# A change to a kernel

A Trainium2 kernel in raw Bass. Each change is traced through the code before it is run; then its result is given, and at the end why.

## The inputs

From the reference program:

~~~python
kernel_name = 'mk_seq_postln_d1_jaxref_r4_f06ab0'
_drawn_inputs = setup_inputs
def setup_inputs(seed: int=0):
    np.random.seed(seed)
    _w = jnp.asarray
    def _L0_attn_setup():
        import jax, jax.numpy as jnp
        import numpy as np
        D_MODEL = 256
        D_STATE = 128
        BATCH = 16
        SEQ = 512
        LN_EPS = 1e-05
        key = jax.random.key(seed)
        ks = jax.random.split(key, 4)
        x = jax.random.normal(ks[0], (BATCH, SEQ, D_MODEL), dtype=jnp.float32)
        A = jax.random.normal(ks[1], (D_STATE, D_STATE), dtype=jnp.float32) * 0.01
        B = jax.random.normal(ks[2], (D_STATE, D_MODEL), dtype=jnp.float32) * 0.01
        C = jax.random.normal(ks[3], (D_MODEL, D_STATE), dtype=jnp.float32) * 0.01
        D = jnp.ones((D_MODEL,), dtype=jnp.float32)
        gamma = jnp.ones((D_MODEL,), dtype=jnp.float32)
        beta = jnp.zeros((D_MODEL,), dtype=jnp.float32)
        return {'x': x, 'A': A, 'B': B, 'C': C, 'D': D, 'gamma': gamma, 'beta': beta}
    _L0_attn_in = _L0_attn_setup()
    def _L0_ffn_setup():
        import jax, jax.numpy as jnp
        import numpy as np
        B, S, H = (2, 1024, 256)
        I = 128
        E = 8
        TOPK = 2
        NGROUP = 2
        TOPK_GROUP = 1
        ROUTED_SCALE = 1.0
        def _silu(x):
            return x * jax.nn.sigmoid(x)
        key = jax.random.key(seed)
        ks = jax.random.split(key, 9)
        def w(k, shape, s=0.05):
            return jax.random.normal(k, shape, dtype=jnp.float32) * s
        return {'hidden_states': jax.random.normal(ks[0], (B, S, H), dtype=jnp.float32), 'router_weight': w(ks[1], (E, H)), 'correction_bias': w(ks[2], (E,)), 'w_gate': w(ks[3], (E, H, I)), 'w_up': w(ks[4], (E, H, I)), 'w_down': w(ks[5], (E, I, H)), 'sw_gate': w(ks[6], (H, I)), 'sw_up': w(ks[7], (H, I)), 'sw_down': w(ks[8], (I, H))}
    _L0_ffn_in = _L0_ffn_setup()
    _d = {'L0_attn_x': _L0_attn_in['x'], 'L0_attn_A': _L0_attn_in['A'], 'L0_attn_B': _L0_attn_in['B'], 'L0_attn_C': _L0_attn_in['C'], 'L0_attn_D': _L0_attn_in['D'], 'L0_attn_gamma': _L0_attn_in['gamma'], 'L0_attn_beta': _L0_attn_in['beta'], 'L0_ffn_router_weight': _L0_ffn_in['router_weight'], 'L0_ffn_correction_bias': _L0_ffn_in['correction_bias'], 'L0_ffn_w_gate': _L0_ffn_in['w_gate'], 'L0_ffn_w_up': _L0_ffn_in['w_up'], 'L0_ffn_w_down': _L0_ffn_in['w_down'], 'L0_ffn_sw_gate': _L0_ffn_in['sw_gate'], 'L0_ffn_sw_up': _L0_ffn_in['sw_up'], 'L0_ffn_sw_down': _L0_ffn_in['sw_down']}
    _x0 = _d['L0_attn_x']
    _d['L0_attn_x'] = jax.random.normal(jax.random.fold_in(jax.random.key(seed), 1), (2, 2048, 256), dtype=_x0.dtype)
    del _x0
    return _d
def setup_inputs(seed=0):
    import zlib
    import numpy as np
    out = dict(_drawn_inputs(seed))
    spreads = {'L0_attn_D': (1.0, 0.2), 'L0_attn_gamma': (1.0, 0.2), 'L0_attn_beta': (0.0, 0.1)}
    factors = {'L0_attn_A': 8.0, 'L0_attn_B': 6.224, 'L0_attn_C': 5.965}
    for name, (base, spread) in spreads.items():
        noise = np.random.default_rng([zlib.crc32(name.encode()), seed]).standard_normal(out[name].shape)
        drawn = base * np.exp(spread * noise) if base else spread * noise
        out[name] = jnp.asarray(drawn.astype(out[name].dtype))
    for name, factor in factors.items():
        out[name] = (out[name] * factor).astype(out[name].dtype)
    return out
~~~

## The kernel

This version passes the check below. Parts that the changes do not touch are left out, as marked.

~~~python
from contextlib import ExitStack
import concourse.bass as bass
from concourse import mybir
ALU = mybir.AluOpType
ACT = mybir.ActivationFunctionType
F32 = mybir.dt.float32
F16 = mybir.dt.float16
I32 = mybir.dt.int32
AX_X = mybir.AxisListType.X
RMAX = bass.bass_isa.ReduceOp.max
P = 128
LN_EPS = 1e-5
MET = 2.0 ** -20
def ssm_moe_kernel(nc, x, A, B, C, D, gamma, beta, router_weight, correction_bias,
                   w_gate, w_up, w_down, sw_gate, sw_up, sw_down, comb_dram, out):
    NB, S, DM = x.shape
    NS = A.shape[0]
    E, _, I = w_gate.shape
    KT = DM // P
    L = NB * S // P
    NCH = P // NB
    WARM = 4
    T4 = 4
    G = L // T4
    GT = T4 * P
    E1 = E + 1
    EPG = E // 2
    assert NS == P and I == P and DM == 2 * P and L % (2 * T4) == 0
    XS = 2.0 ** 11
    WTOP = 14
    with ExitStack() as ctx:
        def sb(name, shape, dt=F32):
            return ctx.enter_context(nc.sbuf_tensor(name, shape, dt))
        def sem(name):
            return ctx.enter_context(nc.semaphore(name))
# ... lines 36 to 38 left out
        states = sb("states", [P, L, P])
# ... lines 40 to 51 left out
        AT = sb("AT", [P, NS])
        BT = sb("BT", [P, KT, NS])
        CT = sb("CT", [P, KT, P])
# ... lines 55 to 79 left out
        comb_all = late[:, 7 * GT:(7 + E) * GT].rearrange("p (e t) -> p e t", e=E)
        x2 = wg[:, :, :, :].rearrange("p e k i -> p (e k i)")[:, 0:2 * T4 * DM].rearrange("p (a t d) -> p a t d", a=2, t=T4)
        y1 = wu[:, :, :, :].rearrange("p e k i -> p (e k i)")[:, 0:T4 * DM].rearrange("p (t d) -> p t d", t=T4)
        z2 = wd[:, :, :].rearrange("p e d -> p (e d)")[:, 0:T4 * DM].rearrange("p (t d) -> p t d", t=T4)
        st = sb("st", [P, 3, T4, 6])
        mv = sb("mv", [P, 3, T4, 2])
# ... lines 86 to 88 left out
        eps = sb("eps", [P, T4])
        x2T = sb("x2T", [P, 2, 2, KT, GT], F16)
        th = sb("th", [P, T4, E])
        score = sb("score", [P, T4, E])
        choice = sb("choice", [P, T4, E])
        more, both = sb("more", [P, T4, E // 2]), sb("both", [P, T4, E // 2])
        top, across, mask, total = (sb(n, [P, T4, 2]) for n in ("top", "across", "mask", "total"))
        ahead, level = sb("ahead", [P, T4, E, E]), sb("level", [P, T4, E, E])
        lower = sb("lower", [P, E, E])
        rank, kept = sb("rank", [P, T4, E]), sb("kept", [P, T4, E])
        h16 = sb("h16", [P, 3, 2, GT], F16)
        comb = sb("comb", [P, T4, E])
        combT = sb("combT", [E, GT])
        bank = [ctx.enter_context(nc.psum_tensor(f"bank{i}", [P, 512], F32)) for i in range(8)]
        ps_scan = bank[4:6]
        ps_xT, ps_mats = bank[0:4], bank[6:8]
        ps_g, ps_u, ps_y = bank[0:2], bank[2:4], bank[4:6]
        ps_comb, ps_misc = bank[6], bank[7]
        x_in = [sem(f"x_in{i}") for i in range(L // T4)]
        x_rest = sem("x_rest")
        AB_in, Cr_in, D_in, vecs_in = sem("AB_in"), sem("Cr_in"), sem("D_in"), sem("vecs_in")
        w_in = [sem(f"w_in{i}") for i in range(3)]
        const_step, consts = sem("const_step"), sem("consts")
        AB_turned, AB_done, Cr_turned, Cr_done = sem("AB_turned"), sem("AB_done"), sem("Cr_turned"), sem("Cr_done")
        xT_turned, xT_first, xT_done = sem("xT_turned"), sem("xT_first"), sem("xT_done")
        seed_clear, scan_mm, scan_tanh = sem("seed_clear"), sem("scan_mm"), sem("scan_tanh")
        met_step, met_part, met_all, met_known = sem("met_step"), sem("met_part"), sem("met_all"), sem("met_known")
        fb_mm, fb_tanh, fb_kept = sem("fb_mm"), sem("fb_tanh"), sem("fb_kept")
        skip_done, res_done = sem("skip_done"), sem("res_done")
        wmax_part, wmax_known, wstep, weights_ready = sem("wmax_part"), sem("wmax_known"), sem("wstep"), sem("weights_ready")
        w_high = [sem(f"w_high{i}") for i in range(5)]
        def ahead_sems(prefix):
            names = ("c_done y1_done st1_done mv1_done scaled1 z1_done st2_done mv2_done x2_ready "
                     "rstd1_ready rstd2_ready x2_turned x2_high x2_low logits_done th_done choice_step route_step").split()
            return {name: sem(prefix + name) for name in names}
        main, again = ahead_sems(""), ahead_sems("again_")
        again_up, again_rstd_step = sem("again_up"), sem("again_rstd_step")
        states_high, states_low, rstd_step, rstd3_ready = sem("states_high"), sem("states_low"), sem("rstd_step"), sem("rstd3_ready")
# ... lines 127 to 135 left out
        out_dram = out.rearrange("b s d -> (b s) d").rearrange("(p l) d -> p l d", l=L)
        chunks = [L // T4 - 1] + list(range(L // T4 - 1))
        pairs = [c * T4 // 2 + j for c in chunks for j in range(T4 // 2)]
        WEIGHT_LOADS = [
            (w_gate.rearrange("e (k p) i -> p (e k) i", p=P), wg[:, 1:E1, :, :].rearrange("p e k i -> p (e k) i"),
             sw_gate.rearrange("(k p) i -> p k i", p=P), wg[:, 0, :, :]),
            (w_up.rearrange("e (k p) i -> p (e k) i", p=P), wu[:, 1:E1, :, :].rearrange("p e k i -> p (e k) i"),
             sw_up.rearrange("(k p) i -> p k i", p=P), wu[:, 0, :, :]),
            (w_down.rearrange("e i d -> i e d"), wd[:, 1:E1, :], sw_down, wd[:, 0, :])]
        NVEC = 3
        FIRST = 2
        HALVES = 2 * (len(pairs) - FIRST)
        PE_AT = {1: (0, 0), 2: (0, 1), 4: (1, 0), 5: (1, 1), 16: (4, 0), 17: (4, 1), 20: (5, 0), 21: (5, 1),
                 24: (6, 0), 25: (6, 1)}
        ACT_AT = {18: 5, 22: 6, 26: 7}
        UP_FROM = 26
        WHOLE = 2
        NUP = 2 * 3 * KT
        CHOICE_STEPS, STEPS = 10, 6
        block = ctx.enter_context(nc.Block())
        @block.sync
        def _(sp):
            def load_x(n):
                parts = [(0, 2, x_in[chunks[n]]), (2, 4, x_rest)] if n == 0 else [(0, 4, x_in[chunks[n]])]
                for t0, t1, arrived in parts:
                    part = slice(chunks[n] * T4 + t0, chunks[n] * T4 + t1)
                    sp.dma_start(xres[:, part, :], x_dram[:, part, :]).then_inc(arrived, 16)
            def load_weights(i):
                routed, to_routed, shared, to_shared = WEIGHT_LOADS[i]
                sp.dma_start(to_routed, routed).then_inc(w_in[i], 16)
                sp.dma_start(to_shared, shared).then_inc(w_in[i], 16)
# ... lines 167 to 185 left out
            def send(tile, count):
                sp.wait_ge(out_ready, tile + count)
                sp.dma_start(out_dram[:, bass.ds(tile, count), :], xskip[:, bass.ds(tile, count), :]).then_inc(out_sent, 16)
            def spread_comb(g):
                sp.wait_ge(combT_ready, g + 1)
                there = comb_dram[:, bass.ds(g * GT, GT)]
                sp.dma_start(there, combT[:, :]).then_inc(comb_written, 16)
                sp.wait_ge(comb_written, (g + 1) * 16)
                for e in range(E):
                    if not isinstance(g, int):
                        sp.wait_ge(h_done, (g - 1) * E + (e + 1))
                    sp.dma_start(comb_all[:, e, :], comb_dram[e, bass.ds(g * GT, GT)].partition_broadcast(P)
                                 ).then_inc(comb_in[e], 16)
# ... lines 199 to 206 left out
        def _(pe):
# ... lines 208 to 210 left out
            for k in range(KT):
                last = pe.transpose(ps_mats[0][:, (k + 1) * P:(k + 2) * P], B_sb[:, k * P:(k + 1) * P], ident[:, :])
            last.then_inc(AB_turned, 1)
            def turn_Cr():
                pe.wait_ge(Cr_in, 16 * 2)
                for k in range(KT):
                    pe.transpose(ps_mats[1][:, k * P:(k + 1) * P], C_sb[:, k, :], ident[:, :])
                for k in range(KT):
                    last = pe.transpose(ps_mats[1][:, KT * P + k * E:KT * P + (k + 1) * E], rw_sb[:, k * P:(k + 1) * P],
                                        ident[0:E, 0:E])
                last.then_inc(Cr_turned, 1)
            def turn_x(n, k):
                pair = pairs[n]
                pe.wait_ge(x_rest if n == 1 else x_in[pair * 2 // T4], 16)
                for j in range(2):
                    last = pe.transpose(ps_xT[(2 * n + k) % 4][:, j * P:(j + 1) * P],
                                        xres[:, pair * 2 + j, k * P:(k + 1) * P], ident[:, :])
                last.then_inc(xT_turned, 1)
            def drive(s, tile):
                if s % 2 == 0 and s < 2 * FIRST:
                    pe.wait_ge(xT_first, s + 2)
                elif s % 2 == 0 and s < L:
                    pe.wait_ge(xT_done, s - 2 * FIRST + 2)
                for k in range(KT):
                    pe.matmul(ps_scan[s % 2][:, 0:P], BT[:, k, :], xT[:, k, tile, :], start=(k == 0), stop=False)
            def scan_step(s, tiles, before):
                if s:
                    pe.wait_ge(scan_tanh, s)
                pe.matmul(ps_scan[s % 2][:, 0:P], AT[:, :], before, start=False, stop=True).then_inc(scan_mm, 1)
                if s + 1 < len(tiles):
                    drive(s + 1, tiles[s + 1])
# ... lines 242 to 249 left out
            for s in range(WARM + L):
# ... lines 251 to 253 left out
                if s == WARM:
                    turn_Cr()
            def piece(e, g, par, sems, halves=(0, 1)):
                for half in halves:
                    if e in (0, 1):
                        if half == 0 and e == 1:
                            pe.wait_ge(sems["y1_done"], g * 2 + 1)
                        elif half == 0 and (not isinstance(g, int) or g):
                            pe.wait_ge(sems["th_done"], g)
                        elif half == 0:
                            pe.wait_ge(Cr_done, 2)
                        dst = ps_misc[:, half * DM:(half + 1) * DM]
                        t = 2 * e + half
                        if isinstance(g, int) and g < WHOLE:
                            last = pe.matmul(dst, states[:, g * T4 + t, :], CT[:, :, :].rearrange("p k d -> p (k d)"),
                                             start=True, stop=True)
                        else:
                            pe.wait_ge(states_low, g - WHOLE + 1)
                            for m, (ps, pc) in enumerate(((0, 0), (0, 1), (1, 0))):
                                last = pe.matmul(dst, states16[:, ps, t, :], C16[:, pc, :, :].rearrange("p k d -> p (k d)"),
                                                 start=(m == 0), stop=(m == 2))
                        last.then_inc(sems["c_done"], 1)
                    elif e in (4, 5):
                        if half == 0 and e == 4:
                            pe.wait_ge(sems["x2_ready"], g * T4 + 2)
                        elif half == 0:
                            pe.wait_ge(sems["x2_low"], g * 2 + 1)
                        for j in range(2):
                            pe.transpose(ps_misc[:, (half * 2 + j) * P:(half * 2 + j + 1) * P],
                                         x2[:, par, 2 * (e - 4) + j, half * P:(half + 1) * P],
                                         ident[:, :]).then_inc(sems["x2_turned"], 1)
                    elif e == 6:
                        if half == 0:
                            pe.wait_ge(sems["x2_low"], g * 2 + 2)
                        for t in (2 * half, 2 * half + 1):
                            n = 0
                            for px, pw in ((0, 0), (0, 1), (1, 0)):
                                for k in range(KT):
                                    last = pe.matmul(ps_misc[:, t * E:(t + 1) * E], x2T[:, par, px, k, t * P:(t + 1) * P],
                                                     rw16[:, pw, k, :], start=(n == 0), stop=(n == 3 * KT - 1))
                                    n += 1
                            last.then_inc(sems["logits_done"], 1)
            def up_products(e, par, b, of=range(NUP)):
                for n in of:
                    ps, w = ((ps_g[b], wg16), (ps_u[b], wu16))[n // (NUP // 2)]
                    m = n % (NUP // 2)
                    pw, px = ((0, 0), (0, 1), (1, 0))[m % 3]
                    last = pe.matmul(ps[:, :], w[:, pw, e, m // 3, :], x2T[:, par, px, m // 3, :],
                                     start=(m == 0), stop=(m == NUP // 2 - 1))
                return last
            def up(g, e, par, b):
                n = g * E1 + e
                if not isinstance(n, int) or n >= 2:
                    pe.wait_ge(gu_done, n - 1)
                if e == 0:
                    pe.wait_ge(main["x2_low"], g * 2 + 2)
                up_products(e, par, b).then_inc(up_done, 1)
            def early_up(n):
                last = up_products(n // NUP, 0, n // NUP, of=(n % NUP,))
                if n % NUP == NUP - 1:
                    last.then_inc(up_done, 1)
            n_up = 0
            for i in range(L):
                s = WARM + L + i
                scan_step(s, tiles, seeds if i == 0 else states[:, i - 1, :])
                if i in PE_AT:
                    e, half = PE_AT[i]
                    piece(e, 0, 0, main, halves=(half,))
                if i == UP_FROM:
                    pe.wait_ge(weights_ready, 5)
                if i >= UP_FROM:
                    for n in (n_up, n_up + 1):
                        early_up(n)
                    n_up += 2
            for n in range(n_up, 2 * NUP):
                early_up(n)
            pe.wait_ge(met_known, 1)
            runs_met = pe.value_load(met[0:1, 0:1], min_val=0, max_val=1)
            with pe.If(runs_met == 0):
                with pe.Fori(0, NCH) as c:
                    with pe.Fori(0, L // 2) as l:
                        for j in range(2):
                            for k in range(KT):
                                pe.matmul(ps_scan[j][:, 0:NB], BT[:, k, :],
                                                 xT[:, k, l * 2 + j, :].rearrange("p (b c) -> p c b", b=NB)[:, c, :],
                                                 start=(k == 0), stop=False)
                            pe.wait_ge(fb_tanh, c * L + l * 2 + (j + 1))
                            pe.matmul(ps_scan[j][:, 0:NB], AT[:, :], fb_state[:, 1 - j, :],
                                      start=False, stop=True).then_inc(fb_mm, 1)
                pe.wait_ge(fb_kept, NCH * L)
                for e in range(E1):
                    piece(e, 0, 0, again)
                for e in range(2):
                    up_products(e, 0, e).then_inc(again_up, 1)
                pe.wait_ge(again["route_step"], STEPS)
            def turn_comb(g):
                pe.wait_ge(main["route_step"], (g + 1) * STEPS)
                if not isinstance(g, int) or g:
                    pe.wait_ge(combT_ready, g)
                for t in range(T4):
                    last = pe.transpose(ps_comb[0:E, t * P:(t + 1) * P], comb[:, t, :], ident[:, :])
                last.then_inc(comb_turned, 1)
            def down_product(e, t, m, start=False):
                ph, pw = ((0, 0), (0, 1), (1, 0))[m]
                return pe.matmul(ps_y[t // 2][:, (t % 2) * DM:(t % 2 + 1) * DM],
                                 h16[:, e % 3, ph, t * P:(t + 1) * P], wd16[:, pw, e, :],
                                 start=start, stop=(e == E1 - 1 and m == 2), skip_group_check=True)
            def down(g, e):
                pe.wait_ge(h_low, g * E1 + (e + 1))
                if e == 0 and (not isinstance(g, int) or g):
                    pe.wait_ge(z2_done, 2 * g)
                for t in range(T4):
                    for m in range(3):
                        last = down_product(e, t, m, start=(e == 0 and t % 2 == 0 and m == 0))
                last.then_inc(down_done, 1)
            def group(g, par, first=False, final=False):
                for e in range(E1):
                    b = (par + e) % 2
                    if e < E1 - 1:
                        if e or not first:
                            up(g, e + 1, par, 1 - b)
                    elif not final:
                        up(g + 1, 0, 1 - par, 1 - b)
                        turn_comb(g + 1)
                    if e:
                        down(g, e - 1)
                    elif not first:
                        down(g - 1, E1 - 1)
                    if not final:
                        piece(e, g + 1, 1 - par, main)
            turn_comb(0)
            group(0, 0, first=True)
            group(1, 1)
            with pe.Fori(1, G // 2 - 1) as two:
                group(two * 2, 0)
                group(two * 2 + 1, 1)
            group(G - 2, 0)
            group(G - 1, 1, final=True)
            pe.wait_ge(h_high, G * E1)
            for t in range(T4):
                for m in range(2):
                    down_product(E1 - 1, t, m)
            pe.wait_ge(h_low, G * E1)
            for t in range(T4):
                down_product(E1 - 1, t, 2).then_inc(last_down, 1)
        @block.scalar
        def _(act):
            def piece(e, g, par, sems):
                if e in (5, 6):
                    half = e - 5
                    act.wait_ge(sems["x2_turned"], g * 8 + 4 * (half + 1))
                    nc.scalar.activation(
                        x2T[:, par, 0, :, half * 2 * P:(half + 1) * 2 * P],
                        ps_misc[:, :].rearrange("p (k t) -> p k t", k=KT), ACT.Copy, scale=XS).then_inc(sems["x2_high"], 1)
                elif e == 7:
                    act.wait_ge(sems["logits_done"], (g + 1) * T4)
                    if not isinstance(g, int) or g:
                        act.wait_ge(sems["choice_step"], g * CHOICE_STEPS)
                    nc.scalar.activation(th[:, :, :], ps_misc[:, 0:T4 * E].rearrange("p (t e) -> p t e", t=T4),
                                         ACT.Tanh, scale=l_un[:, 0:1]).then_inc(sems["th_done"], 1)
            act.wait_ge(seed_clear, 1)
            nc.scalar.activation(act_warm[:, :], seed[:, 0, 0:1], ACT.Silu)
            def step(s, dst):
                act.wait_ge(scan_mm, s + 1)
                nc.scalar.activation(dst, ps_scan[s % 2][:, 0:P], ACT.Tanh).then_inc(scan_tanh, 1)
            for s in range(WARM + L):
                if s in (WARM - 1, WARM + L - 1):
# ... lines 421 to 449 left out
            def silu(g, e, b):
                n = g * E1 + e
                act.wait_ge(up_done, n + 1)
                if not isinstance(n, int) or n >= 2:
                    act.wait_ge(gu_done, n - 1)
                nc.scalar.activation(sg[:, b, :], ps_g[b][:, :], ACT.Silu, scale=g_un[:, 0:1]).then_inc(silu_done, 1)
            def high(g, e, b):
                n = g * E1 + e
                if e:
                    act.wait_ge(h_done, g * E + e)
                else:
                    act.wait_ge(gu_done, n + 1)
                if not isinstance(n, int) or n >= 3:
                    act.wait_ge(down_done, n - 2)
                nc.scalar.activation(h16[:, e % 3, 0, :], h[:, b, :], ACT.Copy).then_inc(h_high, 1)
            def copy_comb(g):
                act.wait_ge(comb_turned, g + 1)
                if not isinstance(g, int) or g:
                    act.wait_ge(comb_written, g * 16)
                nc.scalar.activation(combT[:, :], ps_comb[0:E, 0:GT], ACT.Copy).then_inc(combT_ready, 1)
            def group(g, par, first=False, final=False):
                for e in range(E1):
                    silu(g, e, (par + e) % 2)
                    if e == 0 and first:
                        copy_comb(0)
                    if e == 0 and not first and not final:
                        act.wait_ge(main["c_done"], (g + 1) * T4)
                        nc.scalar.activation(states16[:, 0, :, :], states[:, bass.ds((g + 1) * T4, T4), :],
                                             ACT.Copy, scale=XS).then_inc(states_high, 1)
                    if e == 7 and not final:
                        piece(e, g + 1, 1 - par, main)
                    elif e == 8 and not final:
                        copy_comb(g + 1)
                    high(g, e, (par + e) % 2)
                    if e < 7 and not final:
                        piece(e, g + 1, 1 - par, main)
# ... lines 486 to 493 left out
        def _(dve):
# ... lines 495 to 497 left out
            nc.vector.tensor_copy(AT[:, :], ps_mats[0][:, 0:P])
            nc.vector.tensor_copy(BT[:, :, :].rearrange("p k n -> p (k n)"), ps_mats[0][:, P:(KT + 1) * P]).then_inc(AB_done, 1)
            UN = 2.0 ** -WTOP / XS
            HS = 2.0 ** 15 / (DM * DM * 4)
            WEIGHTS = [
# ... lines 503 to 507 left out
            def greatest(i):
                nc.vector.tensor_reduce(wmax[:, i:i + 1], WEIGHTS[i][1], AX_X, ALU.max,
                                        apply_absolute_value=True).then_inc(wmax_part, 1)
            def scales():
                dve.wait_ge(wmax_known, 1)
# ... lines 513 to 527 left out
            def split(i):
                _, flat, parts = WEIGHTS[i]
                nc.vector.tensor_scalar(parts[:, 0, :], flat, wscale[:, i:i + 1], None, ALU.mult).then_inc(w_high[i], 1)
                dve.wait_ge(w_high[i], 1)
                nc.vector.scalar_tensor_tensor(parts[:, 1, :], flat, wscale[:, i:i + 1], parts[:, 0, :],
                                               ALU.mult, ALU.subtract).then_inc(weights_ready, 1)
            for n in range(FIRST):
                for k in range(KT):
                    dve.wait_ge(xT_turned, 2 * n + k + 1)
                    nc.vector.tensor_copy(xT[:, k, pairs[n] * 2:pairs[n] * 2 + 2, :].rearrange("p j c -> p (j c)"),
                                          ps_xT[2 * n + k][:, 0:2 * P]).then_inc(xT_first, 1)
            dve.wait_ge(Cr_turned, 1)
            nc.vector.tensor_copy(rwT[:, :, :].rearrange("p k n -> p (k n)"),
                                  ps_mats[1][:, KT * P:KT * P + KT * E]).then_inc(Cr_done, 1)
            nc.vector.tensor_copy(CT[:, :, :].rearrange("p k n -> p (k n)"),
                                  ps_mats[1][:, 0:KT * P]).then_inc(Cr_done, 1)
            dve.wait_ge(Cr_done, 2)
            greatest(2)
            greatest(4)
            for i in (0, 1, 3):
                dve.wait_ge(w_in[min(i, 2)], 16 * 2)
                greatest(i)
            scales()
            for i in (0, 1, 3, 2):
                split(i)
            def stats(k, g, src, st_sem, mv_sem, t0, t1):
                for t in range(t0, t1):
                    nc.vector.bn_stats(st[:, k, t, :], src(t)).then_inc(st_sem, 1)
                dve.wait_ge(st_sem, g * T4 + t1)
                nc.vector.memset(carrier[:, :], 0.0)
                for t in range(t0, t1):
                    nc.vector.bn_aggr(mv[:, k, t, :], st[:, k, t, :]).then_inc(mv_sem, 1)
            def piece(e, g, par, sems):
                if e in (1, 2):
                    e -= 1
                    dve.wait_ge(sems["c_done"], g * T4 + 2 * (e + 1))
                    dst, sums = y1[:, 2 * e:2 * e + 2, :], ps_misc[:, :].rearrange("p (j d) -> p j d", j=2)
                    skip = xskip[:, bass.ds(g * T4 + 2 * e, 2), :]
                    if isinstance(g, int) and g < WHOLE:
                        nc.vector.tensor_tensor(dst, sums, skip, ALU.add).then_inc(sems["y1_done"], 1)
                    else:
                        nc.vector.scalar_tensor_tensor(dst, sums, c_un[:, 0:1], skip, ALU.mult, ALU.add
                                                       ).then_inc(sems["y1_done"], 1)
                    dve.wait_ge(sems["y1_done"], g * 2 + (e + 1))
                    stats(0, g, lambda t: y1[:, t, :], sems["st1_done"], sems["mv1_done"], 2 * e, 2 * e + 2)
                    dve.wait_ge(sems["mv1_done"], g * T4 + 2 * (e + 1))
                    for t in (2 * e, 2 * e + 1):
                        nc.vector.scalar_tensor_tensor(y1[:, t, :], y1[:, t, :], mv[:, 0, t, 0:1], gamma_bc[:, :],
                                                       ALU.subtract, ALU.mult).then_inc(sems["scaled1"], 1)
                elif e == 3:
                    dve.wait_ge(sems["rstd1_ready"], g + 1)
                    for t in range(T4):
                        dve.wait_ge(sems["scaled1"], g * T4 + (t + 1))
                        nc.vector.scalar_tensor_tensor(y1[:, t, :], y1[:, t, :], rstd[:, 0, 1, t:t + 1],
                                                       xres[:, g * T4 + t, :], ALU.mult, ALU.add).then_inc(sems["z1_done"], 1)
                    dve.wait_ge(sems["z1_done"], (g + 1) * T4)
                    stats(1, g, lambda t: y1[:, t, :], sems["st2_done"], sems["mv2_done"], 0, T4)
                elif e == 4:
                    dve.wait_ge(sems["rstd2_ready"], g + 1)
                    dve.wait_ge(sems["mv2_done"], (g + 1) * T4)
                    for t in range(T4):
                        nc.vector.tensor_scalar(x2[:, par, t, :], y1[:, t, :], mv[:, 1, t, 0:1],
                                                rstd[:, 1, 1, t:t + 1], ALU.subtract, ALU.mult).then_inc(sems["x2_ready"], 1)
                elif e in (5, 6):
                    half = e - 5
                    dve.wait_ge(sems["x2_high"], g * 2 + half + 1)
                    nc.vector.scalar_tensor_tensor(
                        x2T[:, par, 1, :, half * 2 * P:(half + 1) * 2 * P],
                        ps_misc[:, :].rearrange("p (k t) -> p k t", k=KT), XS,
                        x2T[:, par, 0, :, half * 2 * P:(half + 1) * 2 * P], ALU.mult, ALU.subtract).then_inc(sems["x2_low"], 1)
            tt, ts = nc.vector.tensor_tensor, nc.vector.tensor_scalar
            def choose(g, sems):
                done = 0
                def then(ins):
                    nonlocal done
                    done += 1
                    ins.then_inc(sems["choice_step"], 1)
                    dve.wait_ge(sems["choice_step"], g * CHOICE_STEPS + done)
                dve.wait_ge(sems["th_done"], g + 1)
                then(ts(score[:, :, :], th[:, :, :], 0.5, 0.5, ALU.mult, ALU.add))
                then(tt(choice[:, :, :], score[:, :, :], cbias_bc[:, :].unsqueeze(1).to_broadcast([P, T4, E]), ALU.add))
                by2 = choice[:, :, :].rearrange("p t (q a) -> p t q a", a=2)
                tt(more[:, :, :], by2[:, :, :, 0], by2[:, :, :, 1], ALU.max)
                then(tt(both[:, :, :], by2[:, :, :, 0], by2[:, :, :, 1], ALU.add))
                more2 = more[:, :, :].rearrange("p t (q a) -> p t q a", a=2)
                both2 = both[:, :, :].rearrange("p t (q a) -> p t q a", a=2)
                tt(top[:, :, :], both2[:, :, :, 0], both2[:, :, :, 1], ALU.max)
                then(tt(across[:, :, :], more2[:, :, :, 0], more2[:, :, :, 1], ALU.add))
                then(tt(top[:, :, :], top[:, :, :], across[:, :, :], ALU.max))
                tt(mask[:, :, 0:1], top[:, :, 0:1], top[:, :, 1:2], ALU.is_ge)
                then(tt(mask[:, :, 1:2], top[:, :, 0:1], top[:, :, 1:2], ALU.is_lt))
                by_group = choice[:, :, :].rearrange("p t (q a) -> p t q a", q=2)
                then(tt(by_group, by_group, mask[:, :, :].unsqueeze(3).to_broadcast([P, T4, 2, EPG]), ALU.mult))
                of_j = choice[:, :, :].unsqueeze(2).to_broadcast([P, T4, E, E])
                of_i = choice[:, :, :].unsqueeze(3).to_broadcast([P, T4, E, E])
                tt(ahead[:, :, :, :], of_j, of_i, ALU.is_gt)
                then(tt(level[:, :, :, :], of_j, of_i, ALU.is_equal))
                then(tt(level[:, :, :, :], level[:, :, :, :], lower[:, :, :].unsqueeze(1).to_broadcast([P, T4, E, E]), ALU.mult))
                then(tt(ahead[:, :, :, :], ahead[:, :, :, :], level[:, :, :, :], ALU.add))
                assert done == CHOICE_STEPS, done
            def weigh(g, sems):
                done = 0
                def then(ins):
                    nonlocal done
                    done += 1
                    ins.then_inc(sems["route_step"], 1)
                    dve.wait_ge(sems["route_step"], g * STEPS + done)
                then(nc.vector.tensor_reduce(rank[:, :, :], ahead[:, :, :, :], AX_X, ALU.add))
                flat = [v[:, :, :].rearrange("p t e -> p (t e)") for v in (kept, rank, score)]
                then(nc.vector.scalar_tensor_tensor(flat[0], flat[1], 2.0, flat[2], ALU.is_lt, ALU.mult))
                then(nc.vector.tensor_reduce(total[:, :, 0], kept[:, :, :], AX_X, ALU.add))
                then(ts(total[:, :, 1], total[:, :, 0], 1e-20, None, ALU.add))
                then(nc.vector.reciprocal(total[:, :, 0], total[:, :, 1]))
                if not isinstance(g, int) or g:
                    dve.wait_ge(comb_turned, g)
                then(tt(comb[:, :, :], kept[:, :, :], total[:, :, 0:1].to_broadcast([P, T4, E]), ALU.mult))
                assert done == STEPS, done
            dve.wait_ge(res_done, 2)
            dve.wait_ge(weights_ready, 4)
            for e in range(E1):
                piece(e, 0, 0, main)
                if e == 4:
                    split(4)
            choose(0, main)
            weigh(0, main)
            dve.wait_ge(scan_tanh, WARM + 2 * L)
            nc.vector.tensor_tensor(met_diff[:, :, :],
                                    states[:, L - 1, :].rearrange("p (b c) -> p b c", b=NB)[:, :, 0:NCH - 1],
                                    seed[:, :, 1:NCH], ALU.subtract).then_inc(met_step, 1)
            dve.wait_ge(met_step, 1)
            nc.vector.tensor_reduce(met_row[:, 0:1], met_diff[:, :, :].rearrange("p b c -> p (b c)"), AX_X, ALU.max,
                                    apply_absolute_value=True).then_inc(met_part, 1)
            dve.wait_ge(met_all, 1)
            nc.vector.tensor_scalar(met[:, :], met_row[:, 1:2], MET, None, ALU.is_le).then_inc(met_known, 1)
            dve.wait_ge(met_known, 1)
            runs_met = dve.value_load(met[0:1, 0:1], min_val=0, max_val=1)
            with dve.If(runs_met == 0):
                for e in range(E1):
                    piece(e, 0, 0, again)
                choose(0, again)
                weigh(0, again)
            def inner(g, e, b):
                n = g * E1 + e
                dve.wait_ge(silu_done, n + 1)
                if not isinstance(n, int) or n >= 2:
                    dve.wait_ge(h_low, n - 1)
                if e == 0:
                    nc.vector.scalar_tensor_tensor(h[:, b, :], ps_u[b][:, :], u_un[:, 0:1], sg[:, b, :],
                                                   ALU.mult, ALU.mult).then_inc(gu_done, 1)
                else:
                    nc.vector.scalar_tensor_tensor(gu[:, b, :], ps_u[b][:, :], u_un[:, 0:1], sg[:, b, :],
                                                   ALU.mult, ALU.mult).then_inc(gu_done, 1)
                    dve.wait_ge(gu_done, n + 1)
                    dve.wait_ge(comb_in[e - 1], (g + 1) * 16)
                    nc.vector.tensor_tensor(h[:, b, :], comb_all[:, e - 1, :], gu[:, b, :], ALU.mult).then_inc(h_done, 1)
            def close(step, g, par):
                if step == 0:
                    dve.wait_ge(down_done, (g + 1) * E1)
                    for j in range(2):
                        part = x2[:, par, 2 * j:2 * j + 2, :]
                        nc.vector.scalar_tensor_tensor(z2[:, 2 * j:2 * j + 2, :], ps_y[j][:, :].rearrange("p (j d) -> p j d", j=2), y_un[:, 0:1],
                                                       part, ALU.mult, ALU.add).then_inc(z2_done, 1)
                elif step == 1:
                    dve.wait_ge(z2_done, (g + 1) * 2)
                    stats(2, g, lambda t: z2[:, t, :], st3_done, mv3_done, 0, T4)
                else:
                    dve.wait_ge(rstd3_ready, g + 1)
                    dve.wait_ge(mv3_done, (g + 1) * T4)
                    for t in range(T4):
                        nc.vector.tensor_scalar(xskip[:, g * T4 + t, :], z2[:, t, :], mv[:, 2, t, 0:1],
                                                rstd[:, 2, 1, t:t + 1], ALU.subtract, ALU.mult).then_inc(out_ready, 1)
            def group(g, par, first=False, final=False):
                for e in range(E1):
                    if e == 1 and first:
                        piece(1, 1, 1, main)
                    inner(g, e, (par + e) % 2)
                    if e == 0 and not first and not final:
                        dve.wait_ge(states_high, g + 2 - WHOLE)
                        nc.vector.scalar_tensor_tensor(states16[:, 1, :, :], states[:, bass.ds((g + 1) * T4, T4), :], XS,
                                                       states16[:, 0, :, :], ALU.mult, ALU.subtract).then_inc(states_low, 1)
                    if e in (1, 5, 6) and not first:
                        close((1, 5, 6).index(e), g - 1, 1 - par)
                    if not final:
                        if e > 1 or not first:
                            piece(e, g + 1, 1 - par, main)
                        if e == 7:
                            choose(g + 1, main)
                            weigh(g + 1, main)
            dve.wait_ge(res_done, L // T4)
            group(0, 0, first=True)
            group(1, 1)
            with dve.Fori(1, G // 2 - 1) as two:
                group(two * 2, 0)
                group(two * 2 + 1, 1)
            group(G - 2, 0)
            group(G - 1, 1, final=True)
            g = G - 1
            for half in range(2):
                dve.wait_ge(last_down, 2 * (half + 1))
# ... lines 727 to 737 left out
        def _(pool):
            nc.gpsimd.memset(ident[:, :], 0.0).then_inc(const_step, 1)
            pool.wait_ge(const_step, 1)
            nc.gpsimd.affine_select(out=ident[:, :], in_=ident[:, :], compare_op=ALU.not_equal, fill=1.0, base=0,
                                    pattern=[[-1, P]], channel_multiplier=1).then_inc(consts, 1)
            nc.gpsimd.memset(lower[:, :, :], 1.0).then_inc(const_step, 1)
            pool.wait_ge(const_step, 2)
            nc.gpsimd.affine_select(out=lower[:, :, :], in_=lower[:, :, :], compare_op=ALU.is_gt, fill=0.0, base=0,
                                    pattern=[[1, E], [-1, E]], channel_multiplier=0)
            nc.gpsimd.memset(eps[:, :], LN_EPS)
            nc.gpsimd.memset(neghalf[:, :], -0.5).then_inc(const_step, 1)
            pool.wait_ge(const_step, 3)
            pool.wait_ge(D_in, 16)
            nc.gpsimd.tensor_scalar(D_bc[:, :], D_bc[:, :], 1.0, None, ALU.add).then_inc(const_step, 1)
            pool.wait_ge(const_step, 4)
            def skip(n):
                c = chunks[n]
                pool.wait_ge(x_in[c], 16)
                if n == 0:
                    pool.wait_ge(x_rest, 16)
                nc.gpsimd.tensor_tensor(xskip[:, c * T4:(c + 1) * T4, :], xres[:, c * T4:(c + 1) * T4, :],
                                        D_bc[:, :].unsqueeze(1).to_broadcast([P, T4, DM]), ALU.mult).then_inc(skip_done, 1)
            def residual(n):
                c = chunks[n]
                pool.wait_ge(skip_done, n + 1)
                pool.wait_ge(xT_turned, T4 * (n + 1))
                nc.gpsimd.tensor_tensor(xres[:, c * T4:(c + 1) * T4, :], xres[:, c * T4:(c + 1) * T4, :],
                                        beta_bc[:, :].unsqueeze(1).to_broadcast([P, T4, DM]), ALU.add).then_inc(res_done, 1)
            for n in range(L // T4):
                skip(n)
                if n == 6:
                    pool.wait_ge(wmax_part, 5)
                    nc.gpsimd.partition_all_reduce(wmax_all[:, :], wmax[:, :], P, RMAX).then_inc(wmax_known, 1)
            pool.wait_ge(vecs_in, 16 * NVEC)
            for n in range(L // T4 - 2):
                residual(n)
            def rsqrt(k, g, mv_sem, step_sem, ready, count, t0=0, t1=T4):
                pool.wait_ge(mv_sem, g * T4 + t1)
                nc.gpsimd.tensor_tensor(rstd[:, k, 0, t0:t1], mv[:, k, t0:t1, 1], eps[:, t0:t1], ALU.add).then_inc(step_sem, 1)
                pool.wait_ge(step_sem, count + 1)
                nc.gpsimd.tensor_tensor(rstd[:, k, 1, t0:t1], rstd[:, k, 0, t0:t1], neghalf[:, t0:t1], ALU.pow).then_inc(ready, 1)
            rsqrt(0, 0, main["mv1_done"], rstd_step, main["rstd1_ready"], 0)
            residual(L // T4 - 2)
            rsqrt(1, 0, main["mv2_done"], rstd_step, main["rstd2_ready"], 1)
            residual(L // T4 - 1)
            pool.wait_ge(met_part, 1)
            nc.gpsimd.partition_all_reduce(met_row[:, 1:2], met_row[:, 0:1], P, RMAX).then_inc(met_all, 1)
            pool.wait_ge(met_known, 1)
            runs_met = pool.value_load(met[0:1, 0:1], min_val=0, max_val=1)
            with pool.If(runs_met == 0):
                rsqrt(0, 0, again["mv1_done"], again_rstd_step, again["rstd1_ready"], 0)
                rsqrt(1, 0, again["mv2_done"], again_rstd_step, again["rstd2_ready"], 1)
            def low(g, e, b):
                pool.wait_ge(h_high, g * E1 + (e + 1))
                nc.gpsimd.tensor_tensor(h16[:, e % 3, 1, :], h[:, b, :], h16[:, e % 3, 0, :], ALU.subtract).then_inc(h_low, 1)
            def group(g, par, first=False, final=False):
                count = g * 3 + (2 if first else 1)
                for e in range(E1):
                    low(g, e, (par + e) % 2)
                    if e == 2 and not final:
                        rsqrt(0, g + 1, main["mv1_done"], rstd_step, main["rstd1_ready"], count)
                    elif e == 3 and not final:
                        rsqrt(1, g + 1, main["mv2_done"], rstd_step, main["rstd2_ready"], count + 1)
                    elif e == 5 and not first:
                        rsqrt(2, g - 1, mv3_done, rstd_step, rstd3_ready, count + (0 if final else 2))
            group(0, 0, first=True)
            group(1, 1)
            with pool.Fori(1, G // 2 - 1) as two:
                group(two * 2, 0)
                group(two * 2 + 1, 1)
            group(G - 2, 0)
            group(G - 1, 1, final=True)
            for half in range(2):
                rsqrt(2, G - 1, mv3_done, rstd_step, rstd3_ready, (G - 1) * 3 + 2 + half, 2 * half, 2 * half + 2)
_INS = ["L0_attn_x", "L0_attn_A", "L0_attn_B", "L0_attn_C", "L0_attn_D", "L0_attn_gamma", "L0_attn_beta",
        "L0_ffn_router_weight", "L0_ffn_correction_bias", "L0_ffn_w_gate", "L0_ffn_w_up", "L0_ffn_w_down",
        "L0_ffn_sw_gate", "L0_ffn_sw_up", "L0_ffn_sw_down"]
def kernel(**inputs):
# ... lines 816 to 820 left out
    for name in _INS:
        a = np.ascontiguousarray(inputs[name])
        arrays[f"in_{name}_dram"] = a
        args.append(nc.dram_tensor(f"in_{name}_dram", a.shape, mybir.dt.from_np(a.dtype), kind="ExternalInput").ap())
    shape = inputs["L0_attn_x"].shape
    args.append(nc.dram_tensor("comb_dram", (*inputs["L0_ffn_router_weight"].shape[:1], shape[0] * shape[1]), F32,
                               kind="Internal").ap())
    args.append(nc.dram_tensor("out_0_dram", shape, F32, kind="ExternalOutput").ap())
# ... lines 829 to 832 left out
~~~

## The check

Each version is built for the chip and then run in the instruction-level simulator with its race detector on. The run must end, and the outputs must be finite and agree with the reference within bounds. A version can fail by a data race, a semaphore race, a deadlock, NaN or inf, wrong values, a read of memory that it has not written, or a refusal by the build. The simulator fills memory that was never written with NaN and refuses most reads of bytes that still belong to an earlier tile. The race detector takes semaphore waits and drains, with what follows from them, as order. Queue order serves between TensorE's matmuls and transposes, except in the row-tile case below; on another engine it does not order a compute instruction's write after an earlier compute instruction's read, whatever the distance. It also counts as data races, when nothing orders them, two engines on one PSUM bank and 32-partition quadrant, reads included; two matmuls from different row tiles of one tiling mode into one bank and quadrant; and two Pool instructions in which different Q7 cores both read or both write the same 16 partitions, the cores being counted from each operand's start partition. A wait on an engine's compute instruction covers its earlier compute instructions. Most reads of SBUF or PSUM bytes last written under another tensor's name are refused, padding included.

## Change 1, to the kernel above

~~~diff
--- before.py
+++ after.py
@@ -104,6 +104,7 @@
         ps_xT, ps_mats = bank[0:4], bank[6:8]
         ps_g, ps_u, ps_y = bank[0:2], bank[2:4], bank[4:6]
         ps_comb, ps_misc = bank[6], bank[7]
+        ps_early_C = (bank[6], bank[3])
         x_in = [sem(f"x_in{i}") for i in range(L // T4)]
         x_rest = sem("x_rest")
         AB_in, Cr_in, D_in, vecs_in = sem("AB_in"), sem("Cr_in"), sem("D_in"), sem("vecs_in")
@@ -148,6 +149,7 @@
         PE_AT = {1: (0, 0), 2: (0, 1), 4: (1, 0), 5: (1, 1), 16: (4, 0), 17: (4, 1), 20: (5, 0), 21: (5, 1),
                  24: (6, 0), 25: (6, 1)}
         ACT_AT = {18: 5, 22: 6, 26: 7}
+        EARLY_C = 6
         UP_FROM = 26
         WHOLE = 2
         NUP = 2 * 3 * KT
@@ -309,9 +311,17 @@
                     pe.wait_ge(main["x2_low"], g * 2 + 2)
                 up_products(e, par, b).then_inc(up_done, 1)
             def early_up(n):
+                if n == NUP:
+                    pe.wait_ge(main["y1_done"], 4)
                 last = up_products(n // NUP, 0, n // NUP, of=(n % NUP,))
                 if n % NUP == NUP - 1:
                     last.then_inc(up_done, 1)
+            def early_C(n):
+                t, k = n // KT, n % KT
+                dst = ps_early_C[t // 2][:, (t % 2) * DM + k * P:(t % 2) * DM + (k + 1) * P]
+                last = pe.matmul(dst, states[:, T4 + t, :], CT[:, k, :], start=True, stop=True)
+                if k == KT - 1:
+                    last.then_inc(main["c_done"], 1)
             n_up = 0
             for i in range(L):
                 s = WARM + L + i
@@ -319,6 +329,8 @@
                 if i in PE_AT:
                     e, half = PE_AT[i]
                     piece(e, 0, 0, main, halves=(half,))
+                if 0 <= i - EARLY_C < T4 * KT:
+                    early_C(i - EARLY_C)
                 if i == UP_FROM:
                     pe.wait_ge(weights_ready, 5)
                 if i >= UP_FROM:
@@ -346,6 +358,8 @@
                 for e in range(2):
                     up_products(e, 0, e).then_inc(again_up, 1)
                 pe.wait_ge(again["route_step"], STEPS)
+                for e in range(2):
+                    piece(e, 1, 1, again)
             def turn_comb(g):
                 pe.wait_ge(main["route_step"], (g + 1) * STEPS)
                 if not isinstance(g, int) or g:
@@ -379,7 +393,7 @@
                         down(g, e - 1)
                     elif not first:
                         down(g - 1, E1 - 1)
-                    if not final:
+                    if not final and (e > 1 or not first):
                         piece(e, g + 1, 1 - par, main)
             turn_comb(0)
             group(0, 0, first=True)
@@ -557,11 +571,11 @@
                 nc.vector.memset(carrier[:, :], 0.0)
                 for t in range(t0, t1):
                     nc.vector.bn_aggr(mv[:, k, t, :], st[:, k, t, :]).then_inc(mv_sem, 1)
-            def piece(e, g, par, sems):
+            def piece(e, g, par, sems, ps=ps_misc):
                 if e in (1, 2):
                     e -= 1
                     dve.wait_ge(sems["c_done"], g * T4 + 2 * (e + 1))
-                    dst, sums = y1[:, 2 * e:2 * e + 2, :], ps_misc[:, :].rearrange("p (j d) -> p j d", j=2)
+                    dst, sums = y1[:, 2 * e:2 * e + 2, :], ps[:, :].rearrange("p (j d) -> p j d", j=2)
                     skip = xskip[:, bass.ds(g * T4 + 2 * e, 2), :]
                     if isinstance(g, int) and g < WHOLE:
                         nc.vector.tensor_tensor(dst, sums, skip, ALU.add).then_inc(sems["y1_done"], 1)
@@ -648,6 +662,8 @@
                 piece(e, 0, 0, main)
                 if e == 4:
                     split(4)
+                elif e in (5, 6):
+                    piece(e - 4, 1, 1, main, ps=ps_early_C[e - 5])
             choose(0, main)
             weigh(0, main)
             dve.wait_ge(scan_tanh, WARM + 2 * L)
@@ -666,6 +682,9 @@
                     piece(e, 0, 0, again)
                 choose(0, again)
                 weigh(0, again)
+                for e in (1, 2):
+                    piece(e, 1, 1, again)
+                dve.wait_ge(again["scaled1"], 2 * T4)
             def inner(g, e, b):
                 n = g * E1 + e
                 dve.wait_ge(silu_done, n + 1)
@@ -698,8 +717,6 @@
                                                 rstd[:, 2, 1, t:t + 1], ALU.subtract, ALU.mult).then_inc(out_ready, 1)
             def group(g, par, first=False, final=False):
                 for e in range(E1):
-                    if e == 1 and first:
-                        piece(1, 1, 1, main)
                     inner(g, e, (par + e) % 2)
                     if e == 0 and not first and not final:
                         dve.wait_ge(states_high, g + 2 - WHOLE)
@@ -708,7 +725,7 @@
                     if e in (1, 5, 6) and not first:
                         close((1, 5, 6).index(e), g - 1, 1 - par)
                     if not final:
-                        if e > 1 or not first:
+                        if e > 2 or not first:
                             piece(e, g + 1, 1 - par, main)
                         if e == 7:
                             choose(g + 1, main)
@@ -787,6 +804,7 @@
             with pool.If(runs_met == 0):
                 rsqrt(0, 0, again["mv1_done"], again_rstd_step, again["rstd1_ready"], 0)
                 rsqrt(1, 0, again["mv2_done"], again_rstd_step, again["rstd2_ready"], 1)
+                pool.wait_ge(again["mv1_done"], 2 * T4)
             def low(g, e, b):
                 pool.wait_ge(h_high, g * E1 + (e + 1))
                 nc.gpsimd.tensor_tensor(h16[:, e % 3, 1, :], h[:, b, :], h16[:, e % 3, 0, :], ALU.subtract).then_inc(h_low, 1)
~~~

### Trace

1. Hunks in order; sizes are L=32, G=8, T4=4, KT=2, DM=256, NUP=12.
 - `ps_early_C = (bank[6], bank[3])`: two banks get a further use.
 - `EARLY_C = 6`: window i = 6..13.
 - `early_up` waits `y1_done` 4 at n = 12. New `early_C` reads `states` 4..7 and `CT`, and increments main `c_done`.
 - The scan loop calls `early_C`.
 - The PE fallback adds `piece(0|1, 1, 1, again)`.
 - PE `group` skips pieces 0 and 1 when first.
 - DVE `piece` gains `ps`.
 - The DVE prologue adds pieces 1 and 2 of group 1 after e = 5 and 6.
 - The DVE fallback repeats them and waits `again["scaled1"]` 8.
 - DVE `group(0)` loses pieces 1 and 2.
 - The Pool fallback waits `again["mv1_done"]` 8.

2. `early_C` operands. n = 0..7 gives t = 0,0,1,1,2,2,3,3 at i = 6..13. Scan step i waits `scan_tanh` WARM+L+i, which covers the tanh of states[i-1]. At i=6, states[4] is needed and 5 is present. At i=8, states[5] is needed and 7 is present. At i=12, states[7] is needed and 11 is present. All are second-pass values. `CT` is covered by `Cr_done` 2, which PE met at i=1. Output columns are t%2*256 + k*128, within 512. Each matmul is its own start/stop group; the Trainium skill says first_mm clears bits and not data, so the neighbouring columns survive.

3. Is bank 6 free at i=6? It held the A/B transposes, read by the DVE copies to `AT` and `BT`. Those come before the `Cr_done` increments in DVE order, and PE waits `Cr_done` 2 at i=1. The next writer is `turn_comb(0)`, behind `route_step` 6, which DVE issues after its read of bank 6. Closed on both sides.

4. Is bank 3 free at i=10? As `ps_xT[3]` it is read by the copies behind `xT_first` and `xT_done`. `drive` at s=2 waits `xT_first` 4. At s=30 it waits `xT_done` 30-4+2 = 28, which is HALVES = 2*(16-2). So every x transpose copy finished in the first pass, wherever the left-out lines place it.

5. Bank 3 afterwards is `ps_u[1]`. `early_up` with n = 0..11 uses banks 0 and 2 and runs at i = 26..31. n = 12..23 runs after the loop, on banks 1 and 3. The wait for `y1_done` 4 is at n=12. Group 0 gives 1 and 2; the early pieces give 3 (bank 6) and 4 (bank 3). The DVE read of bank 3 is therefore before the first write by n=18.

6. Counts of `c_done`: i=1,2,4,5 give 1..4, and i=7,9,11,13 give 5..8. DVE `piece(1,1,1)` waits 4+2=6, so t=0,1 in bank 6 are complete. `piece(2,1,1)` waits 8, so bank 3 is complete. While DVE reads bank 6, PE may write bank 3 or 7, never 6. The next increment is for group 2, at 9.

7. Does a cycle arise? DVE after `piece(5,0,0)` needs only PE step 9, and after `piece(6,0,0)` only step 13. PE needed `x2_ready`, at i=16, and `x2_low` 1, at i=20, to get that far. So steps 9 and 13 were passed before those DVE pieces could run. PE's step 24 needs `x2_low` 2, from `piece(6,0,0)`, behind `piece(1,1,1)`, whose count is met. PE's `y1_done` 4 is given before `choose(0)`. No cycle.

8. Is overwriting `y1` ordered after the group 0 reads? DVE queue order is not enough for a write after a read. Tiles 0,1 were read by the `x2` operations incrementing `x2_ready` 1,2. PE waits `x2_ready` 2 and transposes; ACT waits `x2_turned` 4; DVE `piece(5,0,0)` waits `x2_high` 1. That orders them before the write to y1[0:2]. For tiles 2,3, PE e=5 waits `x2_low` 1, a DVE instruction later than all `x2_ready`, and `x2_high` 2 follows from it. DVE waits that in `piece(6,0,0)`. Closed.

9. `xskip` 4..7: formerly read after `res_done` 8, now after only `res_done` 2. Are they written? Chunk 1 is skip(2). Pool issues all eight skips before any residual, and a wait on residual(1) covers earlier Pool instructions. `gamma_bc` is behind `vecs_in`, waited by Pool before the residuals. `xres` of chunk 1 is first used by piece 3, still after `res_done` 8. Closed.

10. `st[:,0]` and `mv[:,0]`. Group 0's bn_aggr reads of `st` are covered by the `mv1_done` waits. DVE's reads of `mv` are covered by the `scaled1` waits in piece 3. Pool's reads precede `rstd1_ready` 1, waited in piece 3. The new waits are `st1_done` and `mv1_done` 6 and 8, as incremented. Pool's next `rsqrt(0,1)` waits `mv1_done` 8, later in DVE order than group 0's reads of `rstd[:,0]`.

11. Removed blocks. PE no longer waits `th_done` 1 in group 0. Bank 7 was last read by ACT's Tanh; `turn_comb(0)` waits `route_step` 6, and `choose` waited `th_done` 1. The next bank 7 write is piece 4 of group 1, behind `x2_ready` 6. DVE in group 0 keeps pieces 3 to 6, so no piece is doubled or lost.

12. ACT's `c_done` wait in group 1 is for 8, now met very early. Does the first write of `states16` lose an order, if it shares bytes? Its allocation is left out. ACT has by then passed silu(1,0), which waits `up_done` 10, issued after every place where the removed PE pieces stood. What the old wait covered on PE is still covered.

13. Fallback on PE. After `again["route_step"]` 6, `piece(0,1,1)` waits `again["th_done"]` 1 and gives `c_done` 5,6. DVE waits 6, reads bank 7 and gives `y1_done` 3; PE `piece(1,1,1)` waits 3 and gives 7,8; DVE waits 8. The states are the new ones, behind `fb_kept`. Bank 7 is free of ACT through `route_step`. The next write there is behind main `x2_ready` 6, later in DVE order.

14. Fallback data. `y1` and `mv` of group 1 from the main pass are overwritten by the again pieces of group 0. The `choose` and `weigh` self-waits in between cover the main reads and writes. Group 1 is then rebuilt. Main `scaled1` and `mv1_done` are already full, so they order nothing about the rebuilt data. DVE waits `again["scaled1"]` 8 and Pool waits `again["mv1_done"]` 8, the totals 4+4. That also orders Pool's later write of `rstd[:,0]` after the again piece 3 reads.

15. Legality: `tensor_tensor` takes one input from PSUM (bank 6 or 3) and one from SBUF, within the skill's limit of one PSUM tensor. No SBUF is added and the PSUM banks are reused under their own names.

16. Weighing. No step left a fault open. The riskiest new access is the early product in bank 3, between the x transposes and `ps_u[1]`. It is closed before by `pe.wait_ge(xT_done, s - 2 * FIRST + 2)` at 28 and after by `pe.wait_ge(main["y1_done"], 4)`. What remains is the left-out ACT code and allocations. The forecast is a pass.

Verdict before the run: it passes the check (chance of passing: 90 in 100).

### Result

The version passed the check.

## Why change 1 passed

A near version failed with a data race:

~~~text
PsumBankConflict: PSUM bank conflict (core 0): PE WRITE(bank3) and the earlier DVE READ(bank3) both use PSUM bank 3, partitions 0-31, and nothing orders them: the earlier instruction is DVE instruction #78 and engine PE is only synchronized with DVE instructions through #77.
Prior Instruction I-3478 : DVE TensorTensor wait:S[c_done]>=8 out=[dt.float32@wu_set+512:[[2304, 128], [1, 512]]] in=[dt.float32@bank3_set:[[512, 128], [1, 512]], dt.float32@xskip_set+1536:[[8192, 128], [1, 512]]] op=AluOpType.add  update:S[y1_done]++1
[cut]
~~~

From that version to this one:

~~~diff
--- before.py
+++ after.py
@@ -312,4 +312,6 @@
                 up_products(e, par, b).then_inc(up_done, 1)
             def early_up(n):
+                if n == NUP:
+                    pe.wait_ge(main["y1_done"], 4)
                 last = up_products(n // NUP, 0, n // NUP, of=(n % NUP,))
                 if n % NUP == NUP - 1:
~~~

Bank 3 is where it could most easily have broken. `early_C` fills it for tiles 2 and 3 of group 1, DVE `piece(2, 1, 1, ...)` reads it, and `early_up` from n = 18 writes it again as `ps_u[1]`. Without the new wait, the last `x2_low` wait of PE in the scan is for 2, at i = 24. That increment comes from the DVE instruction just before the read, likely the #77 of the message; the read is #78.

The near version's message names this pair: a PE write to bank3 against DVE TensorTensor #78. That instruction waits `c_done` >= 8, reads `xskip_set+1536` (tile 6) and updates `y1_done`. The versions differ only in `if n == NUP:` with `pe.wait_ge(main["y1_done"], 4)`. Group 0 gives 1 and 2, bank 6 gives 3, and the bank 3 read gives 4. The wait stands at n = 12, before the first bank 3 write at n = 18; n = 0 to 11 use banks 0 and 2. No cycle follows, since `y1_done` 4 needs no PE work beyond the scan loop, and n = 12 comes after that loop.

The deciding rule is the check's and agrees with the Trainium skill's PSUM page: two engines on one bank and quadrant must be ordered, reads included.

On a chip. No chip run of this version is shown, and a pass in the simulator leaves that open.

The trace in hindsight. The forecast was right. Step 5 decided it: it matched `y1_done` 4 with the DVE read of bank 3 and put the wait ahead of n = 18. The near run confirms that this wait is needed.

Step 6 is false in "While DVE reads bank 6, PE may write bank 3 or 7, never 6". That read follows `x2_high` 1, so PE has passed i = 17, and the bank 3 products ended at i = 13. The next bank 3 writes wait for `y1_done` 4, after the bank 6 read; bank 3 cannot be written then.

Step 4 rested on left-out increments of `xT_done`, and step 12 on the left-out allocation of `states16`; the pass settles both for the simulator. The fallback reasoning in steps 13 and 14 is not shown by any printed run.

To carry over. When a product is moved early into a PSUM bank that has a later owner, find the semaphore value given by the other engine's read itself and check that the next TensorE write to the bank is behind a wait for it, or for a later compute instruction or an explicit drain of that engine, directly or through another engine's waits; the value of the instruction just before does not cover it.
